# A change to a kernel

A Trainium2 kernel in raw Bass. Each change is traced through the code before it is run; then its result is given, and at the end why.

## The inputs

The reference program's inputs, by name, type and shape:

~~~text
x: float32 [2, 256, 512]
ctx_4096: float32 [2, 512, 512]
mask_1x1xSxS2_ff0: float32 [1, 1, 256, 512]
L0_xattn_x1_scale: float32 [1]
L0_xattn_x1_zp: float32 [1]
L0_xattn_x2_scale: float32 [1]
L0_xattn_x2_zp: float32 [1]
L0_ffn_w1: int32 [5504, 64]
L0_ffn_s1: float32 [11008]
L0_ffn_w2: int32 [5504, 64]
L0_ffn_s2: float32 [11008]
L0_ffn_w3: int32 [5504, 64]
L0_ffn_s3: float32 [11008]
L1_xattn_q_proj_w: float32 [4096, 512]
L1_xattn_k_proj_w: float32 [1024, 512]
L1_xattn_v_proj_w: float32 [1024, 512]
L1_xattn_o_proj_w: float32 [512, 4096]
L1_xattn_q_norm_w: float32 [128]
L1_xattn_k_norm_w: float32 [128]
L1_ffn_gate_w: float32 [8, 512]
L1_ffn_gate_b: float32 [8]
L1_ffn_expert_w: float32 [8, 512, 512]
L1_ffn_expert_b: float32 [8, 512]
~~~

## The kernel

This version passes the check below. Parts that the changes do not touch are left out, as marked.

~~~python
# ... lines 1 to 3 stand in the diff
ALU = mybir.AluOpType
ACT = mybir.ActivationFunctionType
AX = mybir.AxisListType
F32 = mybir.dt.float32
F16 = mybir.dt.float16
BF16 = mybir.dt.bfloat16
I32 = mybir.dt.int32
P = 128
B, S, S2, D = 2, 256, 512, 512
T = B * S // P
C = D // P
KT = S2 // P
HEADS, KV, HD = 32, 8, 128
REP = HEADS // KV
G = KV * B
QT = S // P
GROUP = 64
HIDDEN = 1376
HT = -(-HIDDEN // P)
EXPERTS = 8
EPS = 1e-5
Q_BANKS = [0, 1, 4, 5]
STEPS = EXPERTS + T - 1
SC_IOTA, SC_BEFORE, SC_PLACE, SC_TILE8, SC_N, SC_N8 = 0, 512, 640, 644, 648, 648 + STEPS
SC_COLS = SC_N8 + STEPS
CROSS_BANKS = [6, 7, 2, 3]
V_BANKS = [[0, 1, 4, 5], [0, 1, 2, 3]]
TURN_BANKS = {1: [6, 7, 4, 5], 2: [4, 5, 6, 7], 3: [4, 5, 6, 7]}
START_PIECES = [[], [], [(2, [0, 1, 2, 3])], [], [(3, [0, 1])], [(3, [2])], [(3, [3])], []]
# ... lines 33 to 38 stand in the diff
MID = 128.0
BIG = 3.0e38
WV, WQ, WO = 4, 6, 14
ITEMS = 30
ITEM = 2048
FFN_INT, FFN_SC = 1024, 1536
def kernel_program(nc, x_in, stream, nat_in, ffn_int, ffn_scale, mask_in, small_in, shift_in, ident_in, bias_in, sort_in, out):
    with ExitStack() as ctx:
        def sem(name):
            return ctx.enter_context(nc.semaphore(name))
        arena = ctx.enter_context(nc.sbuf_tensor("arena", [P, 204 * 256], F32))
        def at(kib, n, dtype):
            words = n if dtype in (F32, I32) else n // 2
            a = arena[:, kib * 256:kib * 256 + words]
            return a if dtype == F32 else a.bitcast(dtype)
        x_res = at(0, T * D, F32).rearrange("p (t d) -> p t d", t=T)
        xn = at(8, T * D, F32).rearrange("p (t d) -> p t d", t=T)
# ... lines 56 to 82 left out
        q1 = at(192, T * D, BF16).rearrange("p (t n) -> p t n", t=T)
# ... lines 84 to 94 left out
        q_all = at(124, 2 * G * REP * S, F16)
# ... lines 96 to 104 left out
        sort_c = at(120, SC_COLS, F32)
        xs_hi = at(124, C * 512, F16).rearrange("p (c n) -> p c n", c=C)
        xs_lo = at(128, C * 512, F16).rearrange("p (c n) -> p c n", c=C)
        ys = at(132, T * D, F32)
        ys_hi = at(140, T * D, F16).rearrange("p (t d) -> p t d", t=T)
        ys_lo = at(144, T * D, F16).rearrange("p (t d) -> p t d", t=T)
        perm = at(188, T * 512, F16).rearrange("p (t n) -> p t n", t=T)
        permT = at(192, T * 512, F16).rearrange("p (t n) -> p t n", t=T)
        ident_h = at(196, P, F16)
        before = at(197, P, BF16)
        oneT = at(198, T * P, F16)[0:EXPERTS, :].rearrange("e (t n) -> e t n", t=T)
        bias_f = at(200, D, F32)[0:EXPERTS, :]
        bias_hl = [at(202, D, F16)[0:EXPERTS, :], at(203, D, F16)[0:EXPERTS, :]]
# ... lines 118 to 124 stand in the diff
        eps = sb("eps", [P, 1], F32)
        eps_q = sb("eps_q", [P, 1], F32)
        cst = sb("cst", [P, 12], F32)
        gate_hi = sb("gate_hi", [P, C * EXPERTS], F16)
        gate_lo = sb("gate_lo", [P, C * EXPERTS], F16)
        ln_st = sb("ln_st", [P, T, 6], F32)
        ln_mv = sb("ln_mv", [P, T, 2], F32)
        ln_sd = sb("ln_sd", [P, T], F32)
        ln_r = sb("ln_r", [P, T], F32)
        row_sum = sb("row_sum", [P, T], F32)
        row_term = sb("row_term", [P, T], F32)
        table = sb("table", [P, 2], F32)
        sumsq = sb("sumsq", [P, 2, REP], F32)
# ... lines 138 to 150 stand in the diff
        starts = at(151, EXPERTS + 1, F32)
        passed = at(152, EXPERTS - 1, F32)
        step_e = at(153, STEPS, F32)
        step_key = at(154, STEPS, F32)
        tile_key = at(155, T, F32)
        step_mask = at(156, STEPS, F32)
        step_e_int = at(157, STEPS, I32)
        compare = at(158, STEPS * EXPERTS, F32)
        bank = [ctx.enter_context(nc.psum_tensor(f"bank{i}", [P, 512], F32)) for i in range(8)]
        const_in = sem("const_in")
        eps_set = sem("eps_set")
        x_loaded = sem("x_loaded")
        start_in = [sem(f"start_in{c}") for c in range(C)]
# ... lines 164 to 210 left out
        w13_cut_hi = sem("w13_cut_hi")
        w13_cut_lo = sem("w13_cut_lo")
        w2_cut_hi = sem("w2_cut_hi")
        w2_cut_lo = sem("w2_cut_lo")
        ab_done = sem("ab_done")
        silu_a = sem("silu_a")
        h_ready = sem("h_ready")
        h_cut_hi = sem("h_cut_hi")
        h_cut_lo = sem("h_cut_lo")
        ffn_tile = sem("ffn_tile")
        ffn_out = sem("ffn_out")
        scored = sem("scored")
# ... lines 223 to 229 stand in the diff
        pv_done = sem("pv_done")
        o_hi = sem("o_hi")
        o_lo = sem("o_lo")
        o_group = sem("o_group")
        o_out = sem("o_out")
        logits = sem("logits")
        chosen = sem("chosen")
        choice_turned = sem("choice_turned")
        choice_T = sem("choice_T")
        sort_loaded = sem("sort_loaded")
        xn_hi_cut = sem("xn_hi_cut")
        xn_lo_cut = sem("xn_lo_cut")
# ... lines 242 to 257 left out
        def wait(eng, s, count):
            if not (isinstance(count, int) and count <= 0):
                eng.wait_ge(s, count)
        def chunks(a):
            return a.rearrange("p (c n) -> p c n", c=C)
        def q_part(g, lo, at_, n):
            return q_all[:, bass.ds(g * (2 * REP * S) + lo * (REP * S) + at_, n)]
# ... lines 265 to 271 left out
        def _(sp):
            def load_item(r, slot):
                sp.wait_ge(cut_lo, 2 * C if isinstance(r, int) and r < 4 else C * (r - 1))
                sp.dma_start(ring[:, slot, :], stream[r]).then_inc(ring_in[slot], 16)
            def load_ffn(j, par):
                wait(sp, w2_scaled, j - 1)
# ... lines 278 to 285 left out
            sp.dma_start(ident[:], ident_in).then_inc(const_in, 16)
# ... lines 287 to 295 left out
            with sp.Fori(1, HT // 2) as m:
# ... lines 297 to 308 left out
            def q_group(kv, par):
                if not (isinstance(kv, int) and kv == KV - 1):
# ... lines 311 to 315 left out
            with sp.Fori(1, 3) as m:
# ... lines 317 to 320 left out
            def turn_p(g, par, u):
                if u % 4 == 0:
                    wait(sp, pv_done, 2 * g + u // 4 - 3)
# ... lines 324 to 327 left out
            for g in range(G):
                for u in range(8):
                    turn_p(g, g % 2, u)
            for u in range(4):
                sp.wait_ge(p_landed[u], 16 * G)
            load_item(WO + 1, 1)
            sp.wait_ge(pv_done, 2 * G - 3)
            load_item(WO + 2, 0)
            sp.wait_ge(masked, 8 * G)
            sp.wait_ge(pv_done, 2 * G)
# ... lines 338 to 340 left out
            with sp.Fori(9, ITEMS // 2) as m:
# ... lines 342 to 348 left out
        def _(pool):
# ... lines 350 to 356 left out
            for t in range(T):
                then(nc.gpsimd.tensor_scalar(xn[:, t, :], x_res[:, t, :], ln_mv[:, t, 0:1], ln_r[:, t:t + 1],
                                             ALU.subtract, ALU.mult))
                nc.gpsimd.tensor_scalar(xn[:, t, :], xn[:, t, :], cst[:, 0:1], small[:, 1:2],
                                        ALU.mult, ALU.add).then_inc(x_scaled, 1)
            for b in range(B):
                pool.wait_ge(nat_loaded[b], 16)
                raw = nat[:, b, :]
                then(nc.gpsimd.tensor_scalar(raw, raw, cst[:, 1:2], small[:, 3:4], ALU.mult, ALU.add))
# ... lines 366 to 377 left out
            with pool.Fori(1, HT // 2) as m:
# ... lines 379 to 385 left out
            def q_lo_part(kv, t):
                m = 4 * kv + t
                pool.wait_ge(q_cut_hi, m + 1)
                nc.gpsimd.tensor_tensor(q_nat[t][:, D:2 * D], xn[:, t % 2, :], q_nat[t][:, 0:D],
                                        ALU.subtract).then_inc(q_cut_lo, 1)
            with pool.Fori(0, KV) as kv:
                for t in range(T):
                    q_lo_part(kv, t)
            def p_lo_part(k, u):
                pool.wait_ge(p_hi, k + 1)
                nc.gpsimd.tensor_tensor(p_nat[u][:, S2:2 * S2], xn[:, (u + 2) % 4, :], p_nat[u][:, 0:S2],
                                        ALU.subtract).then_inc(p_lo, 1)
            with pool.Fori(0, G) as g:
# ... lines 399 to 402 left out
            for t in range(T):
                pool.wait_ge(xn_hi_cut, t + 1)
                nc.gpsimd.tensor_tensor(xn_lo[:, t, :], xn[:, t, :], xn_hi[:, t, :], ALU.subtract).then_inc(
                    xn_lo_cut, 1)
        @block.scalar
        def _(act):
            def cut(r, par, target, scale, pieces=range(C)):
                for p in pieces:
                    if p == 0:
                        act.wait_ge(ring_in[par], 8 * (r - par))
                    nc.scalar.activation(target[:, p, :], chunks(ring[:, par, :])[:, p, :], ACT.Copy,
                                         scale=scale).then_inc(cut_hi, 1)
            def layer_norm_std(stage, t0, t1):
                act.wait_ge(ln_stats, T * stage + t1)
                nc.scalar.activation(ln_sd[:, t0:t1], ln_mv[:, t0:t1, 1], ACT.Sqrt, bias=eps[:]).then_inc(ln_std, 1)
            def turned_x(stage, tiles=range(T)):
                for t in tiles:
                    act.wait_ge(xT_turned, T * (stage - 1) + t + 1)
                    nc.scalar.activation(xT_hi[:, :, t * P:(t + 1) * P],
                                         bank[TURN_BANKS[stage][t]][:].rearrange("p (c n) -> p c n", c=C),
                                         ACT.Copy).then_inc(xT_cut_hi, 1)
            def norm_square(n, par, square, source, bias=eps, scale=1.0 / HD):
                act.wait_ge(n_proj, n + 1)
                wait(act, n_inv, n - 1)
                for h in range(REP):
                    nc.scalar.activation(square[:, h * HD:(h + 1) * HD], source[:, h * HD:(h + 1) * HD],
                                         ACT.Square, scale=1.0 / W_SCALE,
                                         accum_out=sumsq[:, par, h:h + 1]).then_inc(n_square, 1)
                act.wait_ge(n_square, REP * (n + 1))
                nc.scalar.activation(rms[:, par, :], sumsq[:, par, :], ACT.Sqrt, bias=bias[:],
                                     scale=scale).then_inc(n_rms, 1)
            def norm_hi(n, par, target, weight):
                act.wait_ge(n_turned, n + 1)
                nc.scalar.activation(target, bank[2 + par][:].rearrange("p (h n) -> p h n", h=REP), ACT.Copy,
                                     scale=weight).then_inc(n_hi, 1)
            def first_cut(p):
                act.wait_ge(start_in[p], 32)
                for r in range(2):
                    nc.scalar.activation(cut_target(r)[0][:, p, :], chunks(ring[:, r, :])[:, p, :], ACT.Copy,
                                         scale=[1.0, W_SCALE][r]).then_inc(cut_hi, 1)
# ... lines 443 to 448 left out
            def k_step(half, i, par):
                norm_square(8 * half + i, par, k_square[:, par, :], bank[par])
                if not (isinstance(i, int) and i < 2):
# ... lines 452 to 454 left out
            def v_cut_piece(i):
                piece = bass.ds(i * 512, 512)
                nc.scalar.activation(wv_flat[0][:, piece], ring_flat[:, piece], ACT.Copy,
                                     scale=W_SCALE).then_inc(cut_hi, 1)
# ... lines 459 to 471 left out
            with act.Fori(1, 4) as m:
# ... lines 473 to 478 left out
            nc.scalar.activation(gate_hi[:], small[:, 24:56], ACT.Copy, scale=W_SCALE).then_inc(cst_ready, 1)
            def v_step(half, i, par):
# ... lines 481 to 483 left out
                nc.scalar.activation(v_hi[:, REP * half:REP * half + REP, bass.ds(i * P, P)],
                                     bank[V_BANKS[half][par]][:].rearrange("p (h n) -> p h n", h=REP), ACT.Copy,
                                     scale=1.0 / W_SCALE).then_inc(v_cut_hi, 1)
# ... lines 487 to 491 left out
            def w13_floats(j, par):
                act.wait_ge(w13_nibbles, j + 1)
                wait(act, w13_cut_lo, j - 1)
                nc.scalar.activation(w13_f[par], nib[:, 0:1024], ACT.Copy).then_inc(w13_float, 1)
            def w2_floats(j, par):
                act.wait_ge(w2_nibbles, j + 1)
                wait(act, w2_cut_lo, j - 1)
                nc.scalar.activation(w2_f[par], nib[:, 1024:1536], ACT.Copy).then_inc(w2_float, 1)
            def w13_hi_part(j, par):
                act.wait_ge(w13_scaled, j + 1)
                wait(act, ab_done, j - 1)
                nc.scalar.activation(w13_hi[par], w13_f[par], ACT.Copy, scale=W_SCALE).then_inc(w13_cut_hi, 1)
            def w2_hi_part(j, par):
                act.wait_ge(w2_scaled, j + 1)
                wait(act, ffn_tile, j - 1)
                nc.scalar.activation(w2_hi[par], w2_f[par], ACT.Copy, scale=W_SCALE).then_inc(w2_cut_hi, 1)
            def weights_in(j, par):
                if not (isinstance(j, int) and not 0 <= j + 2 < HT):
                    w2_floats(j + 2, par)
                if not (isinstance(j, int) and j + 3 >= HT):
                    w13_floats(j + 3, 1 - par)
            def weights_cut(j, par):
                if not (isinstance(j, int) and not 0 <= j + 2 < HT):
                    w13_hi_part(j + 2, par)
                if not (isinstance(j, int) and not 0 <= j + 1 < HT):
# ... lines 517 to 527 left out
            def q_cut(kv, par, pieces=range(C)):
                if 0 in pieces and not (isinstance(kv, int) and kv < 2):
                    act.wait_ge(n_proj, 16 + 4 * kv - 4)
                cut(WQ + kv, par, chunks(wq_hi[par]), W_SCALE, pieces)
            def ffn_step(j, par):
                weights_in(j, par)
                act.wait_ge(ab_done, j + 1)
                wait(act, h_ready, j - 1)
                nc.scalar.activation(xn[:, par, :], bank[2 * par][:], ACT.Silu, scale=1.0 / W_SCALE).then_inc(silu_a, 1)
                act.wait_ge(h_ready, j + 1)
                wait(act, ffn_tile, j - 1)
                nc.scalar.activation(h_hi[par], xn[:, 2 + par, :], ACT.Copy).then_inc(h_cut_hi, 1)
# ... lines 540 to 542 left out
            with act.Fori(1, 4) as m:
# ... lines 544 to 551 left out
            def o_cut(kv, par, pieces=range(C)):
                wait(act, o_group, kv - 1)
                first = isinstance(kv, int) and kv < 2
                cut(WO + kv if first else 2 * kv + 13, par if first else 1, chunks(wo_hi[par]), W_SCALE, pieces)
            def q_group(kv, par):
                for t in range(T):
                    if isinstance(kv, int) and kv + 1 >= KV:
                        o_cut(0, 0, Q_PIECES[t])
                    elif not (isinstance(kv, int) and kv == 0):
                        q_cut(kv + 1, 1 - par, Q_PIECES[t])
                    if not (isinstance(kv, int) and kv == 0 and t < 2):
                        q_square_of(kv, t)
            for t in range(T):
                layer_norm_std(2, t, t + 1)
                if t == T - 1:
                    for n in range(2):
                        q_square_of(0, n)
                turned_x(2, [t])
            q_group(0, 0)
            q_group(1, 1)
            with act.Fori(1, 3) as m:
                q_group(2 * m, 0)
                q_group(2 * m + 1, 1)
            q_group(6, 0)
# ... lines 576 to 586 stand in the diff
                        act.wait_ge(cut_lo, C * WO)
# ... lines 588 to 604 stand in the diff
            with act.Fori(2, G) as g:
                for u in range(8):
# ... lines 607 to 618 stand in the diff
            with act.Fori(1, KV // 2) as m:
                e_cut(2 * m - 2, 4 * m + 12, 0)
                o_cut(2 * m, 0)
                e_cut(2 * m - 1, 4 * m + 14, 0)
                o_cut(2 * m + 1, 1)
            e_cut(EXPERTS - 2, ITEMS - 2, 0)
            e_cut(EXPERTS - 1, ITEMS - 1, 1)
            def xn_hi_part(t):
                act.wait_ge(xn_ready, 2 * T + t + 1)
                nc.scalar.activation(xn_hi[:, t, :], xn[:, t, :], ACT.Copy).then_inc(xn_hi_cut, 1)
            layer_norm_std(3, 0, 1)
            layer_norm_std(3, 1, 2)
            for t in range(T):
# ... lines 632 to 639 left out
            for c in range(C):
                act.wait_ge(sort_hi, c + 1)
                nc.scalar.activation(xs_hi[:, c, :], bank[4 + c][:], ACT.Copy).then_inc(xs_hi_ready, 1)
            for t in range(T):
                act.wait_ge(perm_turned, t + 1)
                nc.scalar.activation(permT[:, t, :], bank[4 + t][:].bitcast(F16)[:, 0:512], ACT.Copy).then_inc(
                    permT_ready, 1)
            for t in range(T):
                act.wait_ge(e_added, EXPERTS + t)
                nc.scalar.activation(ys_hi[:, t, :], ys[:, t * D:(t + 1) * D], ACT.Copy).then_inc(ys_hi_cut, 1)
        @block.vector
        def _(dve):
# ... lines 652 to 656 left out
            def cut(c, par, hi, lo, scale, pieces=range(C)):
                for p in pieces:
                    dve.wait_ge(cut_hi, C * c + p + 1)
                    nc.vector.scalar_tensor_tensor(lo[:, p, :], chunks(ring[:, par, :])[:, p, :], scale,
# ... lines 661 to 664 left out
            def layer_norm_out(stage, t):
                dve.wait_ge(ln_std, 1 + T * (stage - 1) + t + 1)
                then(nc.vector.reciprocal(ln_r[:, t:t + 1], ln_sd[:, t:t + 1]))
                nc.vector.tensor_scalar(xn[:, t, :], x_res[:, t, :], ln_mv[:, t, 0:1], ln_r[:, t:t + 1],
# ... lines 669 to 675 left out
            def norm_scale(n, par, unit, source):
                dve.wait_ge(n_rms, n + 1)
                nc.vector.reciprocal(inv_rms[:, par, :], rms[:, par, :]).then_inc(n_inv, 1)
                dve.wait_ge(n_inv, n + 1)
                if unit is k_unit:
                    wait(dve, n_turned, n - 1)
                else:
                    wait(dve, q_cut_lo, n - 17)
                nc.vector.scalar_tensor_tensor(
                    unit[:, par, :].rearrange("p (h n) -> p h n", h=REP),
                    source[:].rearrange("p (h n) -> p h n", h=REP), 1.0 / W_SCALE,
                    inv_rms[:, par, :].unsqueeze(2).broadcast_to([P, REP, HD]), ALU.mult,
# ... lines 688 to 705 left out
            def k_step(half, i, par):
                norm_scale(8 * half + i, par, k_unit, bank[par])
                if not (isinstance(i, int) and i < 2):
# ... lines 709 to 716 left out
            def quantise_tokens(t):
                dve.wait_ge(x_scaled, t + 1)
                then(nc.vector.tensor_scalar(xn[:, t, :], xn[:, t, :], 255.0, 0.0, ALU.min, ALU.max))
                then(nc.vector.tensor_scalar(q1[:, t, :], xn[:, t, :], ROUND, ROUND + MID, ALU.add,
                                             ALU.subtract))
                nc.vector.tensor_reduce(row_sum[:, t:t + 1], q1[:, t, :], AX.X, ALU.add).then_inc(q1_ready, 1)
            def quantise_context(b):
                dve.wait_ge(nat_scaled, b + 1)
                nc.vector.tensor_scalar(q2[:, b, :, :], chunks(nat[:, b, :]), ROUND, ROUND + MID,
                                        ALU.add, ALU.subtract).then_inc(q2_ready, 1)
            def turned_q1(t):
                dve.wait_ge(q1_turned, t + 1)
                nc.vector.tensor_copy(q1T[:, :, t * P:(t + 1) * P],
                                      bank[6 + t % 2][:].bitcast(BF16)[:, 0:KT * P].rearrange(
# ... lines 731 to 737 stand in the diff
                nc.vector.tensor_scalar(cst[:, 3:4], small[:, 1:2], -1.0, MID, ALU.mult, ALU.add)
                then(nc.vector.tensor_scalar(cst[:, 4:5], small[:, 3:4], -1.0, MID, ALU.mult, ALU.add))
                then(nc.vector.tensor_tensor(cst[:, 5:6], cst[:, 3:4], cst[:, 4:5], ALU.mult))
                then(nc.vector.tensor_scalar(cst[:, 5:6], cst[:, 5:6], float(S2), None, ALU.mult))
                then(nc.vector.tensor_scalar(cst[:, 10:11], small[:, 4:5], float(HD) ** -0.25, None, ALU.mult))
                nc.vector.tensor_tensor(cst[:, 11:12], cst[:, 10:11], small[:, 5:6], ALU.mult).then_inc(cst_ready, 1)
                dve.wait_ge(x_loaded, 16)
                layer_norm_stats(0)
            def first_rstd():
                dve.wait_ge(ln_std, 1)
                then(nc.vector.reciprocal(ln_r[:], ln_sd[:]))
                then(nc.vector.tensor_tensor(first[:], ln_r[:], ln_r[:], ALU.mult))
                then(nc.vector.scalar_tensor_tensor(first[:], ln_mv[:, :, 1], eps[:], first[:], ALU.add, ALU.mult))
                then(nc.vector.tensor_scalar(first[:], first[:], -0.5, 1.5, ALU.mult, ALU.add))
                nc.vector.tensor_tensor(ln_r[:], ln_r[:], first[:], ALU.mult).then_inc(ln_rstd, 1)
# ... lines 753 to 771 left out
            with dve.Fori(1, 3) as m:
# ... lines 773 to 793 left out
            then(nc.vector.tensor_scalar(row_term[:], row_sum[:], cst[:, 4:5], cst[:, 5:6], ALU.mult, ALU.add))
# ... lines 795 to 797 left out
            for t in range(T + 1):
                if t < T:
                    dve.wait_ge(cross_done, t + 1)
                    ins = nc.vector.scalar_tensor_tensor(cross[:, t % 2, :], bank[CROSS_BANKS[t]][:],
                                                         row_term[:, t:t + 1], col_term[:, t // QT, :],
                                                         ALU.add, ALU.add)
                    ins.then_inc(cross_used, 1)
                    dve.wait_ge(cross_used, t + 1)
                    then(nc.vector.scalar_tensor_tensor(x_res[:, t, :], cross[:, t % 2, :], cst[:, 2:3],
                                                        x_res[:, t, :], ALU.mult, ALU.add))
# ... lines 808 to 811 left out
            def unpack_w13(j, par):
                dve.wait_ge(ffn_in[par], 16 * (j + 2 - par))
                wait(dve, w13_float, j)
# ... lines 815 to 820 left out
            def unpack_w2(j, par):
                wait(dve, w2_float, j)
# ... lines 823 to 836 left out
            def weights_in(j, par):
                if not (isinstance(j, int) and not 0 <= j + 2 < HT):
                    unpack_w2(j + 2, par)
                if not (isinstance(j, int) and j + 3 >= HT):
                    unpack_w13(j + 3, 1 - par)
            def weights_cut(j, par):
                if not (isinstance(j, int) and not 0 <= j + 2 < HT):
                    w13_lo_part(j + 2, par)
                if not (isinstance(j, int) and not 0 <= j + 1 < HT):
# ... lines 846 to 858 left out
            def ffn_step(j, par):
                weights_in(j, par)
                dve.wait_ge(silu_a, j + 1)
                wait(dve, h_cut_lo, j - 1)
                nc.vector.scalar_tensor_tensor(xn[:, 2 + par, :], xn[:, par, :], 1.0 / W_SCALE,
                                               bank[2 * par + 1][:], ALU.mult, ALU.mult).then_inc(h_ready, 1)
                dve.wait_ge(h_cut_hi, j + 1)
                nc.vector.tensor_tensor(h_lo[par], xn[:, 2 + par, :], h_hi[par], ALU.subtract).then_inc(h_cut_lo, 1)
# ... lines 867 to 869 left out
            with dve.Fori(1, 4) as m:
# ... lines 871 to 876 left out
            def q_norm(kv, t):
                m = 4 * kv + t
                norm_scale(16 + m, t % 2, xn[:, 0:2, :], bank[Q_BANKS[t]])
                dve.wait_ge(n_unit, 16 + m + 1)
                wait(dve, q_landed[t], 16 * kv)
                nc.vector.tensor_scalar(q_nat[t][:, 0:D], xn[:, t % 2, :], 1.0, None, ALU.mult).then_inc(q_cut_hi, 1)
            def residual(stage, done, banks, scale):
                lag = 1 if stage == 2 else 2
                for t in range(T + lag):
                    if t < T:
                        dve.wait_ge(done, t + 1)
                        then(nc.vector.scalar_tensor_tensor(x_res[:, t, :], banks[t][:], scale, x_res[:, t, :],
                                                            ALU.mult, ALU.add))
# ... lines 890 to 898 left out
            def o_cut(kv, par, pieces=range(C)):
                first = isinstance(kv, int) and kv < 2
                cut(WO + kv if first else 2 * kv + 13, par if first else 1, chunks(wo_hi[par]),
                    chunks(wo_lo[par]), W_SCALE, pieces)
            def q_group(kv, par):
                for t in range(T):
                    if isinstance(kv, int) and kv + 1 >= KV:
                        o_cut(0, 0, Q_PIECES[t])
                    elif not (isinstance(kv, int) and kv == 0):
                        q_cut(kv + 1, 1 - par, Q_PIECES[t])
                    if not (isinstance(kv, int) and kv == 0 and t < 2):
                        q_norm(kv, t)
            q_group(0, 0)
            q_group(1, 1)
            with dve.Fori(1, 3) as m:
                q_group(2 * m, 0)
# ... lines 915 to 962 stand in the diff
            dve.wait_ge(pv_done, 2 * G)
            with dve.Fori(1, KV // 2) as m:
                e_cut(2 * m - 2, 4 * m + 12, 0)
                o_cut(2 * m, 0)
                e_cut(2 * m - 1, 4 * m + 14, 0)
                o_cut(2 * m + 1, 1)
            e_cut(EXPERTS - 2, ITEMS - 2, 0)
            e_cut(EXPERTS - 1, ITEMS - 1, 1)
            dve.wait_ge(cst_ready, 2)
            then(nc.vector.scalar_tensor_tensor(gate_lo[:], small[:, 24:56], W_SCALE, gate_hi[:], ALU.mult,
                                                ALU.subtract))
            dve.wait_ge(bias_loaded, 16)
# ... lines 975 to 978 left out
            nc.vector.tensor_copy(ident_h, ident[:])
            residual(3, o_out, bank[0:4], 1.0 / (W_SCALE * O_SCALE))
            def over(a, shape):
                return a.broadcast_to(shape)
# ... lines 983 to 986 left out
            then(nc.vector.scalar_tensor_tensor(lg[:], bank[0][:, 0:T * EXPERTS].rearrange("p (t e) -> p t e", t=T),
                                                1.0 / W_SCALE, over(gate_bias.unsqueeze(1), te), ALU.mult, ALU.add))
            then(nc.vector.tensor_reduce(top[:], lg[:], AX.X, ALU.max))
            then(nc.vector.tensor_tensor(cand[:], lg[:], over(top[:].unsqueeze(2), te), ALU.is_lt))
            then(nc.vector.scalar_tensor_tensor(cand[:], cand[:], float(EXPERTS), over(index.unsqueeze(1), te),
                                                ALU.mult, ALU.add))
            then(nc.vector.tensor_reduce(first[:], cand[:], AX.X, ALU.min))
            chosen_of = over(first[:].unsqueeze(2), te)
            then(nc.vector.tensor_tensor(onehot[:], over(index.unsqueeze(1), te), chosen_of, ALU.is_equal))
            nc.vector.tensor_copy(choice_b, onehot[:])
            nc.vector.tensor_tensor(below, over(iota[:, 0:EXPERTS + 1].unsqueeze(1), [P, T, EXPERTS + 1]),
                                    over(first[:].unsqueeze(2), [P, T, EXPERTS + 1]), ALU.is_gt).then_inc(chosen, 1)
            dve.wait_ge(counted, 1)
            counts = bank[1][:, 0:T * EXPERTS].rearrange("p (t e) -> p t e", t=T)
            then(nc.vector.tensor_tensor(cand[:], onehot[:], counts, ALU.mult))
            nc.vector.tensor_copy(starts, bank[1][:, T * EXPERTS:T * EXPERTS + EXPERTS + 1])
            then(nc.vector.tensor_reduce(place, cand[:], AX.X, ALU.add))
# ... lines 1004 to 1014 left out
            then(nc.vector.tensor_reduce(passed, c73, AX.X, ALU.add))
            then(nc.vector.tensor_tensor(passed, passed, index[:, 0:EXPERTS - 1], ALU.add))
# ... lines 1017 to 1020 left out
            then(nc.vector.tensor_reduce(step_e, ce, AX.X, ALU.add))
            nc.vector.tensor_copy(step_e_int, step_e).then_inc(steps_ready, 1)
            then(nc.vector.scalar_tensor_tensor(step_key, step_e, -7.0, sort_c[:, SC_N8:SC_N8 + STEPS],
                                                ALU.mult, ALU.add))
# ... lines 1025 to 1028 left out
            then(nc.vector.tensor_reduce(tile_key, ct, AX.X, ALU.add))
            then(nc.vector.tensor_tensor(tile_key, tile_key, sort_c[:, SC_TILE8:SC_TILE8 + T], ALU.add))
# ... lines 1031 to 1034 left out
            then(nc.vector.tensor_reduce(step_mask, cm, AX.X, ALU.add))
# ... lines 1036 to 1045 left out
            for n in range(STEPS):
# ... lines 1047 to 1050 left out
                wait(dve, e_added, n)
                nc.vector.scalar_tensor_tensor(rows, bank[n % 4][:], step_mask[:, n:n + 1], rows, ALU.mult,
                                               ALU.add).then_inc(e_added, 1)
# ... lines 1054 to 1056 left out
            for t in range(T):
                dve.wait_ge(moe_out, t + 1)
                nc.vector.tensor_tensor(x_res[:, t, :], bank[4 + t][:], x_res[:, t, :], ALU.add).then_inc(result, 1)
        @block.tensor
        def _(pe):
            def three(out_ap, pairs, start=True, stop=True):
                n = 0
                for (w_hi, w_lo), (m_hi, m_lo) in pairs:
                    for w, m in ((w_hi, m_hi), (w_hi, m_lo), (w_lo, m_hi)):
                        mm = nc.tensor.matmul(out_ap, w, m, start=start and n == 0,
                                              stop=stop and n == 3 * len(pairs) - 1, skip_group_check=True)
                        n += 1
                return mm
            def turn_x(stage, tiles=range(T)):
                for t in tiles:
                    pe.wait_ge(xn_ready, T * (stage - 1) + t + 1)
                    for c in range(C):
                        mm = nc.tensor.transpose(bank[TURN_BANKS[stage][t]][:, c * P:(c + 1) * P], xn[:, t, c * P:(c + 1) * P],
                                                 ident[:])
                    mm.then_inc(xT_turned, 1)
            def norm_turn(n, par, unit):
                pe.wait_ge(n_unit, n + 1)
                wait(pe, n_lo, n - 1)
                for h in range(REP):
                    mm = nc.tensor.transpose(bank[2 + par][:, h * HD:(h + 1) * HD],
                                             unit[:, par, h * HD:(h + 1) * HD], ident[:])
                mm.then_inc(n_turned, 1)
# ... lines 1084 to 1088 left out
            def k_step(half, i, par):
                n = 8 * half + i
                wait(pe, n_unit, n - 1)
                if isinstance(n, int) and n == 0:
                    for c in range(C):
                        pe.wait_ge(cut_lo, 2 * (c + 1))
                        mm = three(bank[0][:], [((cT_hi[:, c, 0:P], cT_lo[:, c, 0:P]),
# ... lines 1096 to 1098 left out
                    mm.then_inc(n_proj, 1)
                else:
                    kv_project(i, par, half, wk_hi, wk_lo).then_inc(n_proj, 1)
                if not (isinstance(n, int) and n < 2):
# ... lines 1103 to 1108 left out
            with pe.Fori(2, 4) as m:
                for u in range(2):
                    k_step(0, 2 * m + u, u)
            pe.wait_ge(cut_lo, C * 4)
            with pe.Fori(0, 4) as m:
                for u in range(2):
                    k_step(1, 2 * m + u, u)
            norm_turn(14, 0, k_unit)
            def v_step(half, i, par):
                n = 8 * half + i
                wait(pe, v_cut_lo, n - 3)
                kv_project(i, V_BANKS[half][par], half, wv_hi, wv_lo).then_inc(v_proj, 1)
            def turn_q1(t):
                pe.wait_ge(q1_ready, t + 1)
# ... lines 1123 to 1129 stand in the diff
                for c in range(KT):
                    mm = nc.tensor.matmul(bank[4 + b][:], ones_b[:], q2[:, b, c, :], start=(c == 0),
                                          stop=(c == KT - 1))
                mm.then_inc(col_sum, 1)
            turn_q1(0)
            turn_q1(1)
            pe.wait_ge(cut_lo, C * (WV + 1))
            v_step(0, 0, 0)
            norm_turn(15, 1, k_unit)
            sum_columns(0)
            sum_columns(1)
            turn_q1(2)
            turn_q1(3)
# ... lines 1143 to 1145 left out
            for t in range(T):
                for c in range(KT):
                    mm = nc.tensor.matmul(bank[CROSS_BANKS[t]][:], q1T[:, c, t * P:(t + 1) * P], q2[:, t // QT, c, :],
                                          start=(c == 0), stop=(c == KT - 1))
                mm.then_inc(cross_done, 1)
# ... lines 1151 to 1160 left out
            with pe.Fori(0, 2) as m:
                for u in range(4):
                    v_step(1, 4 * m + u, u)
            def ffn_ab(j, par):
                pe.wait_ge(w13_cut_lo, j + 1)
                wait(pe, h_ready, j - 1)
                for mat in range(2):
                    mm = three(bank[2 * par + mat][:],
# ... lines 1169 to 1171 left out
                mm.then_inc(ab_done, 1)
            def ffn_down(j, par, start=False, stop=False):
                pe.wait_ge(h_cut_lo, j + 1)
                pe.wait_ge(w2_cut_lo, j + 1)
                for t in range(T):
                    tok = slice(t * P, (t + 1) * P)
                    mm = three(bank[4 + t][:], [((h_hi[par][:, tok], h_lo[par][:, tok]), (w2_hi[par], w2_lo[par]))],
                               start=start, stop=stop)
                    if stop:
                        mm.then_inc(ffn_out, 1)
                if not stop:
                    mm.then_inc(ffn_tile, 1)
# ... lines 1184 to 1189 left out
            with pe.Fori(1, HT // 2) as m:
# ... lines 1191 to 1197 left out
            def token_unit(where, t, w_hi, w_lo, stage=None):
                tok = slice(t * P, (t + 1) * P)
                for c in range(C):
                    if c == C // 2 and stage and t + 1 < T:
                        turn_x(stage, [t + 1])
                    mm = three(where[:], [((xT_hi[:, c, tok], xT_lo[:, c, tok]),
                                           (w_hi[:, c * 512:(c + 1) * 512], w_lo[:, c * 512:(c + 1) * 512]))],
                               start=(c == 0), stop=(c == C - 1))
                return mm
            def q_group(kv, par):
                pe.wait_ge(cut_lo, C * (WQ + kv + 1))
                for t in range(T):
                    n = 16 + 4 * kv + t
                    start = isinstance(kv, int) and kv == 0
                    if start:
                        pe.wait_ge(xT_cut_lo, T + t + 1)
                    wait(pe, n_unit, n - 3)
# ... lines 1215 to 1218 left out
            with pe.Fori(1, KV // 2) as m:
                q_group(2 * m, 0)
                q_group(2 * m + 1, 1)
            def score(g, u):
                wait(pe, masked, 8 * g + u - 3)
                at_ = u // 2 * S + u % 2 * P
                three(bank[u % 4][:], [((q_part(g, 0, at_, P), q_part(g, 1, at_, P)),
                                        (kT_flat[0][:, bass.ds(g * S2, S2)],
                                         kT_flat[1][:, bass.ds(g * S2, S2)]))]).then_inc(scored, 1)
            def values(g, par, pair, c):
                turned = pT[2 * par + pair]
                if c == 0:
                    for u in range(4 * pair, 4 * pair + 4):
                        pe.wait_ge(p_landed[u], 16 * (g + 1))
                    wait(pe, o_lo, 2 * g + pair - 1)
                off = g * S2 + c * P
                mm = three(bank[6 + pair][:], [((v_flat[0][:, bass.ds(off, P)], v_flat[1][:, bass.ds(off, P)]),
                                                (turned[:, c, :], turned[:, KT + c, :]))],
# ... lines 1237 to 1244 stand in the diff
                    values(g - 2, par, 1, u)
            for t in range(T):
                pe.wait_ge(q_landed[t], 16)
            for u in range(8):
                if u < 4:
                    pe.wait_ge(n_unit, 16 + T * KV - 3 + u)
                attend(0, 0, u)
            for u in range(8):
                attend(1, 1, u)
            for t in range(T):
                pe.wait_ge(q_landed[t], 16 * KV)
            with pe.Fori(1, G // 2) as m:
                for par in range(2):
# ... lines 1258 to 1263 stand in the diff
                pe.wait_ge(o_lo, 4 * kv + 4)
                pe.wait_ge(cut_lo, C * (WO + 1 if isinstance(kv, int) and kv == 0 else 2 * kv + 14))
                for t in range(T):
                    pairs = []
                    for h in range(REP):
                        g, at_ = 2 * kv + t // QT, h * S + (t % QT) * P
                        pairs.append(((q_part(g, 0, at_, P), q_part(g, 1, at_, P)),
                                      (wo_hi[par][:, h * D:(h + 1) * D], wo_lo[par][:, h * D:(h + 1) * D])))
                    if stop and t == T - 1:
                        turn_x(3, [0])
                        three(bank[t][:], pairs[:2], start=start, stop=False)
                        turn_x(3, [1])
                        mm = three(bank[t][:], pairs[2:], start=False, stop=True)
                    else:
                        mm = three(bank[t][:], pairs, start=start, stop=stop)
                    if stop:
                        mm.then_inc(o_out, 1)
                if not stop:
                    mm.then_inc(o_group, 1)
            pe.wait_ge(masked, 8 * G)
            o_step(0, 0, start=True)
            o_step(1, 1)
            with pe.Fori(1, KV // 2 - 1) as m:
# ... lines 1287 to 1306 left out
            for t in range(T):
                mm = nc.tensor.matmul(bank[1][:, T * EXPERTS:T * EXPERTS + EXPERTS + 1], ones_b[:], below[:, t, :],
                                      start=(t == 0), stop=(t == T - 1), skip_group_check=True)
            mm.then_inc(counted, 1)
            for t in range(T):
                mm = nc.tensor.transpose(bank[2][0:EXPERTS, t * P:(t + 1) * P], onehot[:, t, :], ident[:])
            mm.then_inc(choice_turned, 1)
            for part, done, where in ((xn_hi, sort_hi, 4), (xn_lo, sort_lo, 0)):
                for c in range(C):
# ... lines 1316 to 1318 left out
                    for t in range(T):
# ... lines 1320 to 1322 left out
                        mm = nc.tensor.matmul(bank[where + c][:], part[:, t, c * P:(c + 1) * P], perm[:, t, :],
                                              start=(t == 0), stop=(t == T - 1))
                    mm.then_inc(done, 1)
            for t in range(T):
                pe.wait_ge(xs_hi_ready, t + 1)
                for i in range(T):
                    mm = nc.tensor.transpose(bank[4 + t][:].bitcast(F16)[:, i * P:(i + 1) * P],
                                             perm[:, t, i * P:(i + 1) * P], ident_h)
                mm.then_inc(perm_turned, 1)
# ... lines 1332 to 1334 left out
            for n in range(STEPS):
                e = nc.values_load(step_e_int[0:1, n:n + 1], engines=(mybir.EngineType.PE,),
                                   min_val=max(0, n - T + 1), max_val=min(EXPERTS - 1, n))
                wait(pe, e_added, n - 3)
# ... lines 1339 to 1347 left out
            for i in range(T):
                pe.wait_ge(ys_lo_cut, i + 1)
                for t in range(T):
                    for part in (ys_hi, ys_lo):
                        last = i == T - 1 and part is ys_lo
                        mm = nc.tensor.matmul(bank[4 + t][:], permT[:, t, i * P:(i + 1) * P], part[:, i, :],
                                              start=False, stop=last, skip_group_check=True)
                    if last:
                        mm.then_inc(moe_out, 1)
def hidden_tiles(a):
    import numpy as np
    pad = np.zeros((HT * P - a.shape[0],) + a.shape[1:], a.dtype)
    return np.concatenate([a, pad]).reshape((HT, P) + a.shape[1:])
def kernel(**inputs):
    import numpy as np
    import concourse.bacc as bacc
    from concourse import mybir as mb
    from concourse.bass_utils import run_bass_kernel_spmd as run
# ... lines 1366 to 1412 left out
    arrays = {"x": x.reshape(B * S, D)[:, order], "stream": np.stack(stream),
              "nat": np.stack([item(c[order][:, order]) for c in context]), "ffn_int": ffn_int, "ffn_scale": ffn_scale,
              "mask": a["mask_1x1xSxS2_ff0"].reshape(S, S2), "small": small, "shift": shift,
              "ident": np.eye(P, dtype=np.float32), "bias": a["L1_ffn_expert_b"][:, order],
# ... lines 1417 to 1425 left out
~~~

## The check

Each version is built for the chip and then run in the instruction-level simulator with its race detector on. The run must end, and the outputs must be finite and agree with the reference within bounds. A version can fail by a data race, a semaphore race, a deadlock, NaN or inf, wrong values, a read of memory that it has not written, or a refusal by the build. The simulator fills memory that was never written with NaN and refuses most reads of bytes that still belong to an earlier tile.

## Change 1, to the kernel above

~~~diff
--- before.py
+++ after.py
@@ -1,3 +1,4 @@
+import math
 from contextlib import ExitStack
 import concourse.bass as bass
 from concourse import mybir
@@ -33,6 +34,7 @@
 Q_PIECES = [[0, 1], [2], [3], []]
 W_SCALE = 64.0
 P_SCALE = 1024.0
+P_LIFT = math.log(P_SCALE)
 O_SCALE = 16.0
 Q_SCALE = float(HD) ** 0.5
 ROUND = 12582912.0
@@ -118,7 +120,7 @@
         def sb(name, shape, dtype):
             return ctx.enter_context(nc.sbuf_tensor(name, shape, dtype))
         ident = sb("ident", [P, P], F32)
-        ident_b = sb("ident_b", [P, P], BF16)
+        ident_b = at(16, P, BF16)
         ones_b = sb("ones_b", [P, P], BF16)
         small = sb("small", [P, 56], F32)
         shift = sb("shift", [P, 6], I32)
@@ -138,13 +140,13 @@
         rms = sb("rms", [P, 2, REP], F32)
         inv_rms = sb("inv_rms", [P, 2, REP], F32)
         nmax = sb("nmax", [P, 4], F32)
-        psum_p = sb("psum_p", [P, 4], F32)
-        inv_p = sb("inv_p", [P, 4], F32)
-        lg = sb("lg", [P, T, EXPERTS], F32)
+        lift = sb("lift", [P, 4], F32)
+        psum_p = sb("psum_p", [P, 8], F32)
+        inv_p = sb("inv_p", [P, 8], F32)
+        inv_row = sb("inv_row", [P, 512], F32)
         top = sb("top", [P, T], F32)
-        cand = sb("cand", [P, T, EXPERTS], F32)
         first = sb("first", [P, T], F32)
-        onehot = sb("onehot", [P, T, EXPERTS], F32)
+        lg, cand, onehot = [at(160 + i, T * EXPERTS, F32).rearrange("p (t e) -> p t e", t=T) for i in range(3)]
         choice_b = at(148, T * EXPERTS, BF16).rearrange("p (t e) -> p t e", t=T)
         below = at(149, T * (EXPERTS + 1), BF16).rearrange("p (t e) -> p t e", t=T)
         place = at(150, T, F32)
@@ -223,7 +225,10 @@
         masked = sem("masked")
         exped = sem("exped")
         inverted = sem("inverted")
-        p_ready = sem("p_ready")
+        lifted = sem("lifted")
+        spread = sem("spread")
+        spread_out = sem("spread_out")
+        o_scaled = sem("o_scaled")
         p_landed = [sem(f"p_landed{u}") for u in range(8)]
         p_hi = sem("p_hi")
         p_lo = sem("p_lo")
@@ -576,11 +581,11 @@
             q_group(7, 1)
             nc.scalar.activation(table[:, 1:2], eps[:], ACT.Exp)
             def o_hi_part(g, pair):
-                act.wait_ge(pv_done, 2 * g + pair + 1)
+                act.wait_ge(o_scaled, 2 * g + pair + 1)
                 nc.scalar.activation(q_part(g, 0, pair * 512, 512), bank[6 + pair][:], ACT.Copy,
-                                     scale=O_SCALE / P_SCALE).then_inc(o_hi, 1)
+                                     scale=O_SCALE).then_inc(o_hi, 1)
             def p_hi_part(g, u):
-                act.wait_ge(p_ready, 8 * g + u + 1)
+                act.wait_ge(exped, 8 * g + u + 1)
                 wait(act, p_landed[u], 16 * g)
                 if isinstance(g, int) and g == 0:
                     if u < 4:
@@ -588,17 +593,25 @@
                     else:
                         act.wait_ge(q_landed[u - 4], 16 * KV)
                 nc.scalar.activation(p_nat[u][:, 0:S2], xn[:, (u + 2) % 4, :], ACT.Copy).then_inc(p_hi, 1)
+            def spread_copy(g, pair):
+                act.wait_ge(spread, 2 * g + pair + 1)
+                wait(act, o_scaled, 2 * g + pair)
+                nc.scalar.activation(inv_row[:], bank[4 + pair][:], ACT.Copy).then_inc(spread_out, 1)
             def attend(g, u):
                 k = 8 * g + u
-                act.wait_ge(masked, k + 1)
-                nc.scalar.activation(xn[:, (u + 2) % 4, :], xn[:, (u + 2) % 4, :], ACT.Exp, bias=nmax[:, u % 4:u % 4 + 1],
-                                     scale=-1.0, accum_out=psum_p[:, u % 4:u % 4 + 1]).then_inc(exped, 1)
                 if u:
                     p_hi_part(g, u - 1)
                 elif not (isinstance(g, int) and g == 0):
                     p_hi_part(g - 1, 7)
-                if u % 4 == 0 and not (isinstance(g, int) and g < 2):
+                act.wait_ge(lifted, k + 1)
+                nc.scalar.activation(xn[:, (u + 2) % 4, :], xn[:, (u + 2) % 4, :], ACT.Exp, bias=lift[:, u % 4:u % 4 + 1],
+                                     scale=-1.0, accum_out=psum_p[:, u:u + 1]).then_inc(exped, 1)
+                if u % 4 == 1 and not (isinstance(g, int) and g < 2):
                     o_hi_part(g - 2, u // 4)
+                if u == 2 and not (isinstance(g, int) and g < 2):
+                    spread_copy(g - 2, 1)
+                if u == 6 and not (isinstance(g, int) and g == 0):
+                    spread_copy(g - 1, 0)
             for g in range(2):
                 for u in range(8):
                     attend(g, u)
@@ -607,12 +620,12 @@
                     attend(g, u)
             p_hi_part(G - 1, 7)
             o_hi_part(G - 2, 0)
-            o_hi_part(G - 2, 1)
-            o_hi_part(G - 1, 0)
+            for g, pair in ((G - 2, 1), (G - 1, 0), (G - 1, 1)):
+                spread_copy(g, pair)
+                o_hi_part(g, pair)
             for u in range(4, 8):
                 act.wait_ge(p_landed[u], 16 * G)
             o_cut(1, 1)
-            o_hi_part(G - 1, 1)
             def e_cut(j, r, slot):
                 cut(r, slot, chunks(we_hi[:, bass.ds(j * ITEM, ITEM)]), W_SCALE)
             act.wait_ge(scored, 8 * G)
@@ -731,7 +744,7 @@
                                           "p (k n) -> p k n", k=KT)).then_inc(q1T_ready, 1)
             def constants_and_stats():
                 dve.wait_ge(const_in, 48)
-                nc.vector.tensor_copy(ident_b[:], ident[:])
+                nc.vector.tensor_copy(ident_b, ident[:])
                 then(nc.vector.reciprocal(cst[:, 0:1], small[:, 0:1]))
                 nc.vector.reciprocal(cst[:, 1:2], small[:, 2:3])
                 nc.vector.tensor_tensor(cst[:, 2:3], small[:, 0:1], small[:, 2:3], ALU.mult)
@@ -915,48 +928,56 @@
                 q_group(2 * m + 1, 1)
             q_group(6, 0)
             q_group(7, 1)
+            def o_scale(g, pair):
+                dve.wait_ge(pv_done, 2 * g + pair + 1)
+                dve.wait_ge(spread_out, 2 * g + pair + 1)
+                nc.vector.tensor_tensor(bank[6 + pair][:], bank[6 + pair][:], inv_row[:],
+                                        ALU.mult).then_inc(o_scaled, 1)
             def o_lo_part(g, pair):
                 dve.wait_ge(o_hi, 2 * g + pair + 1)
                 nc.vector.scalar_tensor_tensor(q_part(g, 1, pair * 512, 512), bank[6 + pair][:],
-                                               O_SCALE / P_SCALE, q_part(g, 0, pair * 512, 512), ALU.mult,
+                                               O_SCALE, q_part(g, 0, pair * 512, 512), ALU.mult,
                                                ALU.subtract).then_inc(o_lo, 1)
-            def invert(k, v):
-                dve.wait_ge(exped, k + 1)
-                nc.vector.reciprocal(inv_p[:, v % 4:v % 4 + 1], psum_p[:, v % 4:v % 4 + 1]).then_inc(inverted, 1)
-            def normalise(k, v):
-                dve.wait_ge(inverted, k + 1)
-                nc.vector.tensor_scalar(xn[:, (v + 2) % 4, :], xn[:, (v + 2) % 4, :], inv_p[:, v % 4:v % 4 + 1],
-                                        P_SCALE, ALU.mult, ALU.mult).then_inc(p_ready, 1)
+            def invert(g, pair):
+                dve.wait_ge(exped, 8 * g + 4 * pair + 4)
+                wait(dve, spread, 2 * g + pair - 1)
+                nc.vector.reciprocal(inv_p[:, 4 * pair:4 * pair + 4], psum_p[:, 4 * pair:4 * pair + 4]).then_inc(
+                    inverted, 1)
             def attend(g, u):
                 k = 8 * g + u
                 first = isinstance(g, int) and g == 0
+                if u % 4 == 0 and not (isinstance(g, int) and g < 2):
+                    o_scale(g - 2, u // 4)
+                if u % 4 == 2 and not (isinstance(g, int) and g < 2):
+                    o_lo_part(g - 2, u // 4)
+                if u == 5:
+                    invert(g, 0)
+                if u == 1 and not first:
+                    invert(g - 1, 1)
                 dve.wait_ge(scored, k + 1)
                 wait(dve, p_lo, k - 3)
                 if first and u == 0:
                     dve.wait_ge(mask_loaded, 16)
                 if first and u in (2, 3):
                     dve.wait_ge(q_cut_lo, T * KV - 3 + u)
-                if not (first and u == 0):
-                    invert(k - 1, u + 7)
                 nc.vector.tensor_tensor_reduce(xn[:, (u + 2) % 4, :], bank[u % 4][:], mask[:, u % 2, :], -1.0, BIG,
                                                ALU.add, ALU.min, nmax[:, u % 4:u % 4 + 1]).then_inc(masked, 1)
-                if not (first and u == 0):
-                    normalise(k - 1, u + 7)
-                if u % 4 == 1 and not (isinstance(g, int) and g < 2):
-                    o_lo_part(g - 2, u // 4)
-            for g in range(2):
+                dve.wait_ge(masked, k + 1)
+                nc.vector.tensor_scalar(lift[:, u % 4:u % 4 + 1], nmax[:, u % 4:u % 4 + 1], P_LIFT, None,
+                                        ALU.add).then_inc(lifted, 1)
+            for g in range(G):
                 for u in range(8):
                     attend(g, u)
-            with dve.Fori(2, G) as g:
-                for u in range(8):
-                    attend(g, u)
-            invert(8 * G - 1, 7)
-            normalise(8 * G - 1, 7)
+            o_scale(G - 2, 0)
+            invert(G - 1, 1)
             o_lo_part(G - 2, 0)
+            o_scale(G - 2, 1)
             o_lo_part(G - 2, 1)
+            o_scale(G - 1, 0)
             o_lo_part(G - 1, 0)
+            o_scale(G - 1, 1)
+            o_lo_part(G - 1, 1)
             o_cut(1, 1)
-            o_lo_part(G - 1, 1)
             def e_cut(j, r, slot):
                 cut(r, slot, chunks(we_hi[:, bass.ds(j * ITEM, ITEM)]), chunks(we_lo[:, bass.ds(j * ITEM, ITEM)]),
                     W_SCALE)
@@ -1123,7 +1144,7 @@
                 wait(pe, q1T_ready, t - 1)
                 for c in range(KT):
                     mm = nc.tensor.transpose(bank[6 + t % 2][:].bitcast(BF16)[:, c * P:(c + 1) * P],
-                                             q1[:, t, c * P:(c + 1) * P], ident_b[:])
+                                             q1[:, t, c * P:(c + 1) * P], ident_b)
                 mm.then_inc(q1_turned, 1)
             def sum_columns(b):
                 pe.wait_ge(q2_ready, b + 1)
@@ -1237,8 +1258,20 @@
                            start=(c == 0), stop=(c == KT - 1))
                 if c == KT - 1:
                     mm.then_inc(pv_done, 1)
+            def spread_sums(g, pair):
+                pe.wait_ge(inverted, 2 * g + pair + 1)
+                wait(pe, spread_out, 2 * g + pair - 1)
+                for j in range(4):
+                    u = 4 * pair + j
+                    mm = nc.tensor.transpose(bank[4 + pair][:, j * P:(j + 1) * P],
+                                             inv_p[:, u:u + 1].broadcast_to([P, P]), ident[:])
+                mm.then_inc(spread, 1)
             def attend(g, par, u):
                 score(g, u)
+                if u == 2 and not (isinstance(g, int) and g == 0):
+                    spread_sums(g - 1, 0)
+                if u == 6 and not (isinstance(g, int) and g == 0):
+                    spread_sums(g - 1, 1)
                 if u >= 4 and not (isinstance(g, int) and g == 0):
                     values(g - 1, 1 - par, 0, u - 4)
                 if u < 4 and not (isinstance(g, int) and g < 2):
@@ -1258,6 +1291,8 @@
                     for u in range(8):
                         attend(2 * m + par, par, u)
             for g, pair in ((G - 2, 1), (G - 1, 0), (G - 1, 1)):
+                if g == G - 1:
+                    spread_sums(g, pair)
                 for c in range(KT):
                     values(g, g % 2, pair, c)
             def o_step(kv, par, start=False, stop=False):
~~~

### Trace

1. Hunks in order.
 - `import math` and `P_LIFT = math.log(P_SCALE)`, which is ln 1024.
 - `ident_b` moves from its own tensor to `at(16, P, BF16)`.
 - `lift` [P,4] and `inv_row` [P,512] are new; `psum_p` and `inv_p` grow to 8 columns; `lg`, `cand`, `onehot` move to `at(160..162)`.
 - `p_ready` goes; `lifted`, `spread`, `spread_out`, `o_scaled` come.
 - ACT: `o_hi_part` waits on `o_scaled`, `p_hi_part` on `exped`; `spread_copy` is new; `attend` is reordered; the tail changes.
 - DVE: `o_scale` is new, `invert` works per pair, `normalise` goes, the loop is unrolled, the tail changes.
 - PE: `spread_sums` into banks 4 and 5, in `attend` and in the tail.

2. Space. Does SBUF still hold? The arena takes 204 KiB, leaving about 4096 bytes of the usable 208 KiB. The printed small tensors are ident 512, ones_b 256, small 224, shift 24, eps pair 8, cst 48, gates 128, ln_st 96, ln_mv 32, four of 16 (64), table 8, sumsq/rms/inv_rms 96, nmax and lift 32, psum_p and inv_p 64, inv_row 2048, top and first 32. The sum is 3672 bytes; each rounded to 32 gives 3904. It fits on the printed lines.

3. Arithmetic. DVE leaves xn = -(s+m) and nmax = -max. Exp with `scale=-1.0` and bias nmax + ln 1024 gives 1024·e^(s-max), at most about 1024, safe in F16. `psum_p` is 1024·sum, so `inv_p` is 1/(1024·sum). Bank 6+pair times that is the normalised output, then `scale=O_SCALE`; the old route was P_SCALE in, O_SCALE/P_SCALE out. The scales agree.

4. Layout. Transposing `inv_p[:, u:u+1].broadcast_to([P, P])` puts inv_p[q,u] at column j·128+q on every partition. The `values` output has head dimension on partitions and 512 queries as columns, and `score` uses `at_ = u // 2 * S + u % 2 * P` = 128u, so column block j belongs to u = 4·pair+j. They line up. Operand legality: an fp32 transpose out to fp32 PSUM, from SBUF with a zero step along the free dimension; partitions still come from dim 0. `o_scale` has one PSUM input and one SBUF input and writes fp32, which the Trainium skill's PSUM page allows VectorE (at most one PSUM tensor input).

5. Buffers of the softmax step. Can DVE overwrite `lift[u%4]` before Exp k-4 read it? `wait(dve, p_lo, k - 3)` needs p_lo of k-4, which follows p_hi of k-4, which waits `exped` k-3. Closed, and the same for xn. `lifted` follows `dve.wait_ge(masked, k + 1)`, so Exp sees both xn and lift. `p_hi_part` waits `exped` 8g+u+1 before reading xn on its own engine.

6. `psum_p`. Column u is rewritten by Exp (g+1,u), gated by `lifted` 8(g+1)+u+1. invert(g,0) sits at DVE (g,5) and invert(g,1) at DVE (g+1,1), ahead of (g+1,0) and (g+1,4) on the same strict-FIFO queue, with self-waits on `masked` between. Reads: invert waits exped 8g+4·pair+4, all four columns.

7. `inv_p`. invert waits spread 2g+pair-1, the count after spread_sums(g-1,pair). PE waits inverted 2g+pair+1. Both directions hold.

8. Banks 4 and 5. Q_BANKS used them for t = 2, 3. The first spread_sums(0,0) comes in PE attend(1,2), after `pe.wait_ge(n_unit, 16 + T * KV - 3 + u)` reached 48 at u=3 of g=0, so the q tiles there have been consumed. Reuse: wait spread_out 2g+pair-1 = after spread_copy(g-1,pair). After the loop, TURN_BANKS[3] writes bank 4 in the stopping `o_step`, behind o_lo of its kv, which for kv=7 is 32 and so behind every copy. No bank conflict there.

9. `inv_row`, one buffer. spread_copy(g,pair) waits o_scaled 2g+pair, the previous o_scale; o_scale waits spread_out 2g+pair+1. Banks 6 and 7: o_scale after pv_done, o_hi after o_scaled, o_lo after o_hi, and the next `values` waits o_lo 2g+pair-1. Each pair of engines is ordered.

10. Deadlock, first trips. g=0: no spread, no o work; DVE (0,5) does invert(0,0), exped 4, reached. g=1: DVE (1,1) invert(0,1), exped 8; PE (1,2) spread(0,0), inverted 1; PE (1,6) spread(0,1), inverted 2; ACT (1,6) copy(0,0), o_scaled 0 skipped. g=2: DVE (2,0) o_scale(0,0) needs pv_done 1 from PE (1,7) and spread_out 1; ACT (2,1) o_hi, o_scaled 1; DVE (2,2) o_lo, o_hi 1; ACT (2,2) copy(0,1), spread 2, o_scaled 1; PE (2,3) finishes values(0,1); DVE (2,4) o_scale(0,1), pv_done 2, spread_out 2; ACT (2,5) o_hi; DVE (2,6) o_lo.

11. Middle trip g=8. PE (8,0) values(6,1,0) waits o_lo 12, from DVE (7,6). PE (8,2) spread(7,0): inverted 15 from DVE (7,5), spread_out 13 from ACT (7,6). PE (8,6) spread(7,1): inverted 16 from DVE (8,1), spread_out 14 from ACT (8,2), itself needing o_scaled 13 from DVE (8,0). Every need points to an earlier u.

12. Tail, G=16. The loops leave o_scale and o_lo done through (13,1), copies through (14,0), spreads through (14,1). DVE: o_scale(14,0) pv_done 29, spread_out 29; invert(15,1) exped 128, spread 30; o_lo(14,0) o_hi 29. ACT: o_hi(14,0) o_scaled 29; copy(14,1) spread 30; o_hi(14,1) o_scaled 30. PE: values(14,1) o_lo 28; spread(15,0) inverted 31, spread_out 29; values(15,0) o_lo 29; spread(15,1) inverted 32, spread_out 30; values(15,1) o_lo 30. DVE o_scale(15,0) needs 31 and 31, both supplied; (15,1) ends at 32. Each index occurs once. `o_cut(1, 1)` now follows the last o parts on both engines, and PE waits o_lo and cut_lo before `o_step`.

13. Removed waits. `p_ready` was waited only in `p_hi_part`, replaced. o_hi writes q_part(g,0), which score(g) read; o_scaled follows pv_done, which follows those scores on PE.

14. `lg`, `cand`, `onehot` at 160 to 162 KiB lie inside `q_all` (124 to 188). The printed DVE writers stand after `residual(3, o_out, ...)`, so behind the last `o_step` reads; `compare` at 158 spans 352 bytes. Printed neighbours do not touch 160.

15. `ident_b` at 16 KiB: written once by `nc.vector.tensor_copy(ident_b, ident[:])`, read by `turn_q1`. xn ends at 16 KiB, but the lines naming the buffer at 16 are left out, so an overwrite between the two cannot be excluded or shown from the print.

16. Weighing. The counts balance, banks and buffers are ordered both ways, and the values agree. The riskiest printed access is PE writing bank 4+pair, closed by `wait(pe, spread_out, 2 * g + pair - 1)`; the unseen tenant of 16 KiB remains the doubt. A pass is forecast, with a race on `ident_b` as the likeliest alternative.

Verdict before the run: it passes the check (chance of passing: 80 in 100).

### Result

The version passed the check.

## Why change 1 passed

A near version deadlocked:

~~~text
DeadlockException: Deadlock detected!
simulate(): machine quiescent with 49 timeline(s) still parked — deadlock:
  core 0 I-1703: parked on SemWait { wait: SyncWait { sync_type: semaphore, id: 178, ant_name: Some("o_scaled"), wait_mode: sem_ge_imm, wait_value: Some(31), wait_reg: None }, receive_overhead_ns: 8 }
  core 0 I-3038: parked on SemWait { wait: SyncWait { sync_type: semaphore, id: 177, ant_name: Some("spread_out"), wait_mode: sem_ge_imm, wait_value: Some(31), wait_reg: None }, receive_overhead_ns: 7 }
[cut]
~~~

From that version to this one:

~~~diff
--- before.py
+++ after.py
@@ -609,6 +609,8 @@
                 if u % 4 == 1 and not (isinstance(g, int) and g < 2):
                     o_hi_part(g - 2, u // 4)
-                if u % 4 == 3 and not (isinstance(g, int) and g == 0):
-                    spread_copy(g - 1, u // 4)
+                if u == 2 and not (isinstance(g, int) and g < 2):
+                    spread_copy(g - 2, 1)
+                if u == 6 and not (isinstance(g, int) and g == 0):
+                    spread_copy(g - 1, 0)
             for g in range(2):
                 for u in range(8):
@@ -619,7 +621,7 @@
             p_hi_part(G - 1, 7)
             o_hi_part(G - 2, 0)
-            o_hi_part(G - 2, 1)
-            o_hi_part(G - 1, 0)
-            o_hi_part(G - 1, 1)
+            for g, pair in ((G - 2, 1), (G - 1, 0), (G - 1, 1)):
+                spread_copy(g, pair)
+                o_hi_part(g, pair)
             for u in range(4, 8):
                 act.wait_ge(p_landed[u], 16 * G)
@@ -964,8 +966,5 @@
                 nc.vector.tensor_scalar(lift[:, u % 4:u % 4 + 1], nmax[:, u % 4:u % 4 + 1], P_LIFT, None,
                                         ALU.add).then_inc(lifted, 1)
-            for g in range(2):
-                for u in range(8):
-                    attend(g, u)
-            with dve.Fori(2, G) as g:
+            for g in range(G):
                 for u in range(8):
                     attend(g, u)
~~~

The place most easily broken is the drain after the softmax loops. The rule comes from the code: `o_scale(G - 1, 0)` waits `spread_out` at 2·15+0+1 = 31 and `o_scale(G - 1, 1)` at 32, so ACT must run one `spread_copy` for each of the 32 (g, pair) indices.

In this version the loop's last copies are (13,1) at g=15, u=2 and (14,0) at u=6, which leaves the count at 29. The tail line `for g, pair in ((G - 2, 1), (G - 1, 0), (G - 1, 1)):` followed by `spread_copy(g, pair)` brings it to 30, 31 and 32, each before its `o_hi_part`.

The near version copied with `spread_copy(g - 1, u // 4)` at u=3 and u=7. At g=15 that made (14,0) and (14,1), so the count stopped at 30, and its tail held no `spread_copy` call. The message fits exactly. One instruction is parked on `spread_out` at 31, which is DVE's `o_scale(15, 0)`. Another is parked on `o_scaled` at 31, which is ACT's `o_hi_part(15, 0)`, waiting for that same `o_scale`. The message names no engine; the counts point to these two as the likely instructions.

On a chip. No chip run of this version is shown, and a pass in the simulator leaves that open.

The trace in hindsight. The cause was reached. Step 12 decided it: it counts copies through (14,0) out of the loops, has ACT make (14,1) in the tail, and finds the 31 that `o_scale(15,0)` needs "both supplied". Steps 10 and 11 recount correctly: `spread_out` 13 comes from copy (6,0) at ACT (7,6), and 14 from copy (6,1) at ACT (8,2). The byte sums 3672 and 3904 in step 2 also hold.



Step 15 rested on left-out lines. The pass settles, for the simulator, that nothing overwrites `ident_b` at 16 KiB before `turn_q1` reads it. It likewise bears out step 2's fit and step 14's placement of `lg`, `cand` and `onehot`.

To carry over. When a software-pipelined stage is added with its trips lagging the loop, count the trips that the loop leaves undone and check that each engine's tail makes exactly those, up to the largest semaphore value that a consumer waits for.
